# A change to a kernel

A Trainium2 kernel in raw Bass. Each change is traced through the code before it is run; then its result is given, and at the end why.

## The kernel

This version passes the check below. Parts that the changes do not touch are left out, as marked.

~~~python
from contextlib import ExitStack
import concourse.bass as bass
from concourse import mybir
F32 = mybir.dt.float32
F16 = mybir.dt.float16
U32 = mybir.dt.uint32
ALU = mybir.AluOpType
ACT = mybir.ActivationFunctionType
AX = mybir.AxisListType
P = 128
STEPS = 64
SEQS = 2
TOK = STEPS * SEQS
LAYERS = 2
LATER_CONSTS = (44, 60, 80)
EXPERTS = 8
FFNS = 1 + EXPERTS
START = 15
LAG = STEPS + 12
RING = 2 * STEPS
HALVES = 2 * STEPS
LEAD_HI, LEAD_LO = 5, 3
FIRST_SPLIT = {LEAD_HI: -2 * HALVES + 97, LEAD_LO: -2 * HALVES + 104}
BEHIND = 3
SPAN = (-10, 54)
SECOND_SPAN = (12, 54)
SECOND_ROOM = 6
SECOND_DELAY = 40
MOST, ROOM = 5, 4.9
VECTOR_FREE, VECTOR_FRONT, VECTOR_ROOM = 169, 245, 412
PASSES = dict(turned=1.2, project_v=2, project_u=2, project_b=0.6, read_out=1.6, logits=0.5)
VECTOR_NS = dict(stats_x=210, moments_x=110, normed=250, y=220, stats_y=210, moments_y=110, x=220, stats=210,
                 moments=110, low=210, top_logit=90, total=90, inv_total=90, top_probs=90, top_index=180,
                 inv_pair=80, inverse=160)
MULTIPLY_NS, GATHER_NS = 200, 275
REACH = 7
BANK_FREE = 3
EPS = 1e-5
GUARD = 1e-20
X_SCALE = 16.0
W_SCALE = 64.0
UNSCALE = 1.0 / (X_SCALE * W_SCALE)
H_SCALE = 16384.0
H_GRID = H_SCALE / 2048
ROUND = 1.5 * 2 ** 23 * H_GRID
SLOTS = 12
STATE = SEQS * SLOTS
COPIES = 4
C_STEP = 7
HI, LO = 5, 11
GATE, GATE_STEP, INVERSE = 3, 8, 8
FACTORS = (0.0, -1.0 / H_SCALE, H_SCALE / 2, 0.0, 1.0, 1.0, -1.0, 2.0 / H_SCALE, 0.0, -H_SCALE, -0.5, 0.0)
Z_SCALE = H_SCALE * W_SCALE
GATE_GUARD = 1.0 - 2.0 ** -23
PIECES = 8
# ... lines 56 to 63 left out
AT_JOIN = dict(read_out=55, x=57)
AT_FFN = dict(
# ... lines 66 to 81 left out
JOIN = dict(dve=["x"], pool=[], pe=["read_out"], act=[])
FFN_IN = dict(
    dve=["stats", "moments", "top_logit", "total", "inv_total", "top_probs",
         "top_index", "inv_pair"],
    pool=["eps", "rstd", "shift", "shifted", "exps", "probs", "pair", "guarded", "weights", "index_f",
          "first", "second", "mix"],
    pe=["turned", "logits"],
    act=["normed", "high", "full", "logits_copied"])
class Window:
    def __init__(self, n):
        self.static = n
    def parity(self, d):
        return (self.static + d) % 2
    def tile(self, d):
        return self.static + d
    def active(self, d, tiles):
        return 0 <= self.static + d < tiles
    def count(self, per, d, c, layer=0):
        return max(per * (self.static + d) + c, 0)
class Stage:
    def __init__(self, steps, sems):
        self.steps, self.sem = steps, sems
    def past(self, win, eng, step, d):
        steps = self.steps[eng]
        return win.count(len(steps), d, steps.index(step) + 1)
def macaron(nc, x, ln_g, ln_b, w_in, b_in, b_vh, b_h_row, w_h, w_out, b_out, gate_w, expert_gate,
            expert_up, expert_down, shared_gate, shared_up, shared_down, out):
    T = x.shape[1]
    TILES = T // STEPS
    F = shared_down.shape[0]
    CHUNKS = -(-F // P)
    CH = [min(P, F - c * P) for c in range(CHUNKS)]
    JOBS = FFNS * CHUNKS
    FIRST, LAST = -2, TILES + 2
    with ExitStack() as ctx:
        def sb(name, shape, dt=F32):
            return ctx.enter_context(nc.sbuf_tensor(name, shape, dt))
        def sem(name):
            return ctx.enter_context(nc.semaphore(name))
        w32 = [sb(f"w32_{g}", [P, FFNS * F]) for g in range(2)]
        w_hi = [sb(f"w_hi{g}", [P, FFNS * F], F16) for g in range(2)]
        w_lo = [sb(f"w_lo{g}", [P, FFNS * F], F16) for g in range(2)]
        wd = sb("wd", [P, JOBS, P])
        wi = sb("wi", [P, LAYERS, 2 * P])
        wh = sb("wh", [P, LAYERS, P])
# ... lines 127 to 134 left out
        bias_part = [sb(f"bias_part{n}", [P, LAYERS, P], F16) for n in range(3)]
        bias_rows = [sb(f"bias_rows{n}", [P, LAYERS, P], F16) for n in range(3)]
        factors = sb("factors", [P, SLOTS])
        bo = sb("bo", [P, LAYERS, P])
        ones = sb("ones", [P, TOK], F16)
        ident = sb("ident", [P, P])
        experts = sb("experts", [P, EXPERTS])
        minus_half = sb("minus_half", [P, 1])
        shift = sb("shift", [TOK, 1])
        euler = sb("euler", [P, EXPERTS])
        warm = sb("warm", [P, 1])
        x0 = [sb(f"x0_{q}", [TOK, P]) for q in range(2)]
        acc_a = [sb(f"acc_a{q}", [TOK, P]) for q in range(2)]
        x1 = [sb(f"x1_{q}", [TOK, P]) for q in range(2)]
        x2 = [sb(f"x2_{q}", [TOK, P]) for q in range(2)]
        acc_b = [sb(f"acc_b{q}", [TOK, P]) for q in range(2)]
        xs = [sb(f"xs{q}", [P, 2, 2 * TOK], F16) for q in range(2)]
        comb = {h: [sb(f"comb_{h}{q}", [TOK, EXPERTS]) for q in range(2)] for h in "ab"}
        silu = [sb(f"silu{q}", [P, 2 * TOK]) for q in range(2)]
        hidden = [sb(f"hidden{q}", [P, 2 * TOK]) for q in range(BEHIND)]
        y0b = [sb(f"y0b{q}", [TOK, P]) for q in range(2)]
        y1b = [sb(f"y1b{q}", [TOK, P]) for q in range(2)]
        y0 = sb("y0", [TOK, P])
        y1 = sb("y1", [TOK, P])
        hist = sb("hist", [P, (RING - LAG + 2 * (RING + RING - LAG) + STEPS) * STATE], F16)
        coef = [[sb(f"coef{l}{q}", [P, TOK, SLOTS]) for q in range(2)] for l in range(LAYERS)]
        feed = [sb(f"feed{q}", [P, LAYERS, SEQS, SLOTS]) for q in range(2)]
        wh16 = [sb(f"wh16_{n}", [P, LAYERS, P], F16) for n in ("hi", "lo")]
        wo16 = [sb(f"wo16_{n}", [P, LAYERS, P], F16) for n in ("hi", "lo")]
        u_tanh = [sb(f"u_tanh{l}", [P, TOK]) for l in range(LAYERS)]
        xn = [sb(f"xn{l}", [TOK, P]) for l in range(LAYERS)]
        xaT = [sb(f"xaT{l}", [P, TOK]) for l in range(LAYERS)]
        st = {s: sb(f"st_{s}", [TOK, 6]) for s in ("x", "y0", "y1", "fa", "fb")}
        mv = {s: sb(f"mv_{s}", [TOK, 2]) for s in ("x", "y0", "y1", "fa", "fb")}
        ve = {s: sb(f"ve_{s}", [TOK, 1]) for s in ("x", "y0", "y1", "fa", "fb")}
        rs = {s: sb(f"rs_{s}", [TOK, 1]) for s in ("x", "y0", "y1", "fa", "fb")}
        sh = {s: sb(f"sh_{s}", [TOK, 1]) for s in ("y1", "fa", "fb")}
        fn = {h: sb(f"fn_{h}", [TOK, P]) for h in "ab"}
        fT = {h: sb(f"fT_{h}", [P, TOK]) for h in "ab"}
        rt = {h: {n: sb(f"rt_{n}_{h}", [TOK, w], U32 if n == "index" else F32)
                  for n, w in dict(logits=8, top=8, shifted=8, exps=8, total=1, inv=1, probs=8,
                                   ptop=8, index=8, pair=1, guarded=1, ipair=1, weights=2,
                                   index_f=2, first=8, second=8).items()} for h in "ab"}
        zb = [[ctx.enter_context(nc.psum_tensor(f"zb{l}{q}", [P, 512], F32)) for q in range(2)]
              for l in range(LAYERS)]
        gu = [ctx.enter_context(nc.psum_tensor(f"gu{q}", [P, 2, 2 * TOK], F32)) for q in range(2)]
        dn = [ctx.enter_context(nc.psum_tensor(f"dn{q}", [P, 512], F32)) for q in range(2)]
        w_loaded = sem("w_loaded")
        gw_loaded = sem("gw_loaded")
        G_PARTS = [(0, 1), (1, 3), (3, 5), (5, 7), (7, 8), (8, 9)]
        D_PARTS = [(0, 1)] + [(e, min(e + 4, FFNS)) for e in range(1, FFNS, 4)]
        g_loaded = [sem(f"g_loaded{n}") for n in range(len(G_PARTS))]
        d_loaded = [sem(f"d_loaded{n}") for n in range(len(D_PARTS))]
        x_loaded = sem("x_loaded")
        out_stored = sem("out_stored")
        small_loaded = sem("small_loaded")
        consts_dve = sem("consts_dve")
        consts_pool = sem("consts_pool")
        rnn_hi = sem("rnn_hi")
        SMALL_LOADS = 3 + 3 * LAYERS
        RECURRENT_CONSTS = 5 + 2 + SLOTS + 6
        TOKEN_CONSTS = RECURRENT_CONSTS + 1 + 2
        POOL_CONSTS = TOKEN_CONSTS + 3 + BEHIND
        SCALED, HALF_BIAS = 2, 3
        BIAS_CONSTS, DVE_CONSTS = (11, 21), 13
# ... lines 200 to 207 left out
        silu_ready = sem("silu_ready")
        hid_ready = {h: sem(f"hid_ready_{h}") for h in "ab"}
        dn_ready = sem("dn_ready")
        acc_done = {h: sem(f"acc_done_{h}") for h in "ab"}
        def stage(name, steps):
            return Stage(steps, {e: sem(f"{name}_{e}") for e, s in steps.items() if s})
        in1, in2, join = stage("in1", IN1), stage("in2", IN2), stage("join", JOIN)
        ffn_in = {h: stage(f"ffn_in_{h}", FFN_IN) for h in "ab"}
        block = ctx.enter_context(nc.Block())
        def windows(run, first=FIRST):
            for n in range(first, LAST + 1):
                run(Window(n))
        def rnn_slot(win, k):
            g = win.static * STEPS + k // 2 - START
            return g if k % 2 == 0 and 0 <= g < T + LAG else None
        def layer_step(g, l):
            n = g - l * LAG
            return divmod(n, STEPS) if 0 <= n < T else None
        def ahead(win, k):
            for d in (1, 2):
                at = k + (2 - d) * HALVES - (SECOND_DELAY if win.tile(d) == 1 else 0)
                if win.active(d, TILES) and 0 <= at < HALVES:
                    yield at, d
        def h_count(g, l):
            return min(max(g - l * LAG, 0), T)
        def span_of(n):
            return SECOND_SPAN if n == 0 else SPAN
        tables = (IN1, AT_IN1), (IN2, AT_IN2), (JOIN, AT_JOIN), (FFN_IN, AT_FFN["a"]), (FFN_IN, AT_FFN["b"])
        taken = [0.0] * STEPS
        vector = [[0, 0] for _ in range(STEPS)]
        for stage_steps, at in tables:
            for step, passes in PASSES.items():
                if step in at:
                    taken[at[step] // 2 % STEPS] += passes
            for step in stage_steps["dve"] + (["low"] if "low" in at else []):
                vector[at[step] // 2 % STEPS][at[step] % 2] += VECTOR_NS[step.rstrip("01234567")]
        def deal(n):
            first, end = span_of(n)
            room = [ROOM - taken[slot % STEPS] for slot in range(first, end + STEPS)]
            if n == 0:
                room[:START - first] = [much + SECOND_ROOM for much in room[:START - first]]
            share = 10 * JOBS / sum(room[:end - first])
            todo = [(j, u) for j in range(JOBS + BEHIND) for u in range(10) if u not in (1, 3)]
            dealt, slot, left, used = {}, 0, room[0] * share, taken[first % STEPS]
            last = {}
            def free(unit):
                return unit[1] < 4 or unit[0] < 2 or slot >= last.get(unit[0] - 2, slot) + BANK_FREE
            while todo:
                down = todo[0][1] in (0, 2)
                size = 2 if down else 1
                ahead_of = next((unit for unit in todo if unit[1] > 3), None)
                if free(todo[0]) and left >= size - 0.5 and (used + size <= MOST or left > 4):
                    unit = todo.pop(0)
                elif left >= 0.5 and down and used + 1 <= MOST and ahead_of and free(ahead_of):
                    unit = ahead_of
                    todo.remove(unit)
                    size = 1
                else:
                    slot += 1
                    left += room[slot] * share
                    used = taken[(first + slot) % STEPS]
                    continue
                if unit[1] > 3:
                    last[unit[0]] = slot
                dealt[unit] = n * STEPS + first + slot
                left -= size
                used += size
            return dealt
        def plan():
            products, silus, multiplies = {}, {}, {h: {} for h in "ab"}
            downs, gathers = {h: {} for h in "ab"}, {h: {} for h in "ab"}
            units = {n: deal(n) for n in range(-1, TILES + 3)}
            busy = {}
            def over(slot, half=0, more=0):
                work = busy.get(slot, vector[slot % STEPS])
                front, rest = work[0] + (0 if half else more), work[1] + (more if half else 0)
                return max(0, max(VECTOR_FREE, front) + rest - VECTOR_ROOM, front - VECTOR_FRONT)
            def put(places, ns):
                slot, half = min(places, key=lambda place: over(*place, ns) - over(place[0]))
                busy.setdefault(slot, list(vector[slot % STEPS]))[half] += ns
                return 2 * slot + half
            for n, slots in units.items():
                for j in range(JOBS):
                    for p in range(6):
                        products.setdefault(slots[j, 4 + p], {}).setdefault((n, j), []).append(p)
                    made = max(slots[j, 4 + p] for p in range(6)) + 1
                    silus.setdefault(2 * made, []).append((n, j))
                    for m, h in enumerate("ab"):
                        multiplies[h].setdefault(put([(made + m, 1 - m)], MULTIPLY_NS), []).append((n, j))
                        downs[h].setdefault(2 * slots[j + BEHIND, 2 * m] + 1, []).append((n, j))
            for n, slots in units.items():
                for j in range(CHUNKS - 1, JOBS, CHUNKS):
                    slot = slots[j + BEHIND, 2]
                    for h in "ab":
                        slot += 1
                        end = slot + 1
                        if 3 <= n <= TILES + 1:
                            after, i = divmod(n * JOBS + j + 1 + CHUNKS, JOBS)
                            end = min(slot + REACH, (n + 1) * STEPS if j == JOBS - 1 else slot + REACH,
                                      units[after][i + BEHIND, 0] if after in units else slot + REACH)
                        at = put([(s, half) for s in range(slot, max(end, slot + 1)) for half in (0, 1)], GATHER_NS)
                        gathers[h].setdefault(at, []).append((n, j))
                        slot = at // 2
            return products, silus, multiplies, downs, gathers
        product_slots, silu_at, multiply_at, down_at, gather_at = plan()
        first_products = sorted((slot, j) for slot, jobs in product_slots.items() for n, j in jobs if n == -1)
        begin = [2 * next(slot for slot, i in first_products if i == j) for j in range(JOBS)]
        def jobs_at(win, k, at):
            for n, j in at.get(win.static * HALVES + k, ()):
                w = n - win.static
                if halves(win, w):
                    yield j, w, halves(win, w)
        def products_at(win, k):
            if k % 2 == 0:
                for (n, j), passes in product_slots.get(win.static * STEPS + k // 2, {}).items():
                    w = n - win.static
                    for g in range(2):
                        if halves(win, w) and [p for p in passes if p // 3 == g]:
                            yield j, w, halves(win, w), g, [p % 3 for p in passes if p // 3 == g]
        def splits_at(win, k, lead):
            for e in range(FFNS):
                for g in range(2):
                    if (FIRST_SPLIT[lead] if e == 0 else begin[max(e * CHUNKS - lead + g, 0)]) == win.static * HALVES + k:
                        yield e, g
        def wide(win, w, e):
            n = win.static + w
            return 0 <= n <= TILES or n == TILES + 1 and e < FFNS // 2 + 1
        def halves(win, w):
            return [(h, d) for h, d in (("a", w + 1), ("b", w - 3)) if win.active(d, TILES)]
        def span(on):
            return slice(0 if on[0][0] == "a" else TOK, 2 * TOK if on[-1][0] == "b" else TOK)
        def at_step(buf, t):
            return buf[:, SEQS * t:SEQS * (t + 1), :].rearrange("p s c -> p (s c)")
        def place(g, l):
            return (l * RING + (g - l * LAG) % RING) * STATE
        def states(g, on, slot):
            at = place(g, on[0])
            step = place(g, 1) - at if len(on) > 1 else STATE
            return hist[:, at:at + len(on) * step].rearrange("p (l x) -> p l x", l=len(on))[:, :, slot:STATE:SLOTS]\
                .unsqueeze(3).to_broadcast([P, len(on), SEQS, COPIES])
        cols = {"a": slice(0, TOK), "b": slice(TOK, 2 * TOK)}
        rows = [slice(e * F + c * P, e * F + c * P + CH[c]) for e in range(FFNS) for c in range(CHUNKS)]
        @block.sync
        def _(sp):
            def window(win):
                d = 2
                if win.active(d, TILES):
                    sp.wait_ge(acc_done["a"], win.count(FFNS, 0, 1))
                    sp.wait_ge(ffn_in["a"].sem["act"], ffn_in["a"].past(win, "act", "normed", d - 1))
                    for s in range(SEQS):
                        t = win.tile(d)
                        src = x[s, bass.ds(t * STEPS, STEPS), :]
                        sp.dma_start(x0[win.parity(d)][s:TOK:SEQS, :], src)\
                          .then_inc(x_loaded, 16)
                d = -3
                if win.active(d, TILES):
                    sp.wait_ge(acc_done["b"], win.count(FFNS, d, FFNS))
                    sp.wait_ge(out_stored, win.count(32, d, 0))
                    for s in range(SEQS):
                        t = win.tile(d)
                        dst = out[s, bass.ds(t * STEPS, STEPS), :]
                        sp.dma_start(dst, acc_b[win.parity(d)][s:TOK:SEQS, :])\
                          .then_inc(out_stored, 16)
# ... lines 371 to 373 left out
            def load_gate_up(n):
                a, b = G_PARTS[n]
                for g, shared, routed in ((0, shared_gate, expert_gate), (1, shared_up, expert_up)):
                    src = shared if n == 0 else routed[:, (a - 1) * F:(b - 1) * F]
                    sp.dma_start(w32[g][:, a * F:b * F], src).then_inc(g_loaded[n], 16)
            def load_down(n):
                a, b = D_PARTS[n]
                if n == 0:
# ... lines 382 to 385 left out
                    sp.dma_start(wd_v[0:CH[-1], 0, CHUNKS - 1, :], shared_down[F - CH[-1]:F, :])\
                      .then_inc(d_loaded[0], 16)
                else:
                    for c in range(CHUNKS):
                        sp.dma_start(wd_v[0:CH[c], a:b, c, :],
# ... lines 391 to 409 left out
        def _(pool):
# ... lines 411 to 413 left out
            pool.iota(experts[:], pattern=[[1, EXPERTS]], base=0, channel_multiplier=0,
                      allow_small_or_imprecise_dtypes=True).then_inc(consts_pool, 1)
            pool.wait_ge(consts_pool, 4)
            pool.affine_select(out=ident[:], in_=ident[:], compare_op=ALU.not_equal, fill=1.0,
                               base=0, pattern=[[-1, P]], channel_multiplier=1)\
                .then_inc(consts_pool, 1)
            def recurrent_consts():
                for l in range(LAYERS):
                    pool.memset(hist[:, place(l * LAG - 1, l):place(l * LAG - 1, l) + STATE], 0.0).then_inc(consts_pool, 1)
                for slot, value in enumerate(FACTORS):
                    pool.memset(factors[:, slot:slot + 1], value).then_inc(consts_pool, 1)
                for q in range(2):
                    pool.memset(feed[q][:], 0.0).then_inc(consts_pool, 1)
                pool.wait_ge(consts_pool, 5 + 2 + SLOTS + 2)
                for q in range(2):
                    for slot, value in ((4, ROUND), (5, -ROUND)):
                        pool.memset(feed[q][:, :, :, slot], value).then_inc(consts_pool, 1)
            def gate_consts(n):
                q, l = divmod(n, 2)
                pool.tensor_copy(coef[l][q][:], factors[:].unsqueeze(1).to_broadcast([P, TOK, SLOTS]))\
                    .then_inc(consts_pool, 1)
            recurrent_consts()
            gate_consts(0)
            def token_consts():
                for q in range(2):
                    pool.memset(xs[q][:, :, cols["b"]], 0.0).then_inc(consts_pool, 1)
            def idle_consts():
                for q in range(BEHIND):
                    pool.memset(hidden[q][:, cols["b"]], 0.0).then_inc(consts_pool, 1)
            def rstd(win, stg, name, d, moments, suffix=""):
                pool.wait_ge(stg.sem["dve"], stg.past(win, "dve", moments, d))
                pool.tensor_scalar(ve[name][:], mv[name][:, 1:2], EPS, None, ALU.add).then_inc(stg.sem["pool"], 1)
                pool.wait_ge(stg.sem["pool"], stg.past(win, "pool", "eps" + suffix, d))
                pool.tensor_tensor(rs[name][:], ve[name][:], minus_half[:], ALU.pow).then_inc(stg.sem["pool"], 1)
            def shift_by(win, stg, name, d, suffix=""):
                pool.wait_ge(stg.sem["pool"], stg.past(win, "pool", "rstd" + suffix, d))
                pool.tensor_scalar(sh[name][:], mv[name][:, 0:1], rs[name][:, 0:1], -1.0, ALU.mult, ALU.mult)\
                    .then_inc(stg.sem["pool"], 1)
            def route(win, h, k, d, q):
# ... lines 453 to 462 left out
                if k == at["probs"]:
                    pool.wait_ge(stg.sem["dve"], stg.past(win, "dve", "inv_total", d))
                    pool.tensor_scalar(r["probs"][:], r["exps"][:], r["inv"][:], None, ALU.mult).then_inc(stg.sem["pool"], 1)
                if k == at["pair"]:
                    pool.wait_ge(stg.sem["dve"], stg.past(win, "dve", "top_probs", d))
                    pool.tensor_tensor(r["pair"][:], r["ptop"][:, 0:1], r["ptop"][:, 1:2], ALU.add).then_inc(stg.sem["pool"], 1)
                    pool.wait_ge(stg.sem["pool"], stg.past(win, "pool", "pair", d))
                    pool.tensor_scalar(r["guarded"][:], r["pair"][:], GUARD, None, ALU.add).then_inc(stg.sem["pool"], 1)
                if k == at["mix"]:
                    pool.wait_ge(stg.sem["dve"], stg.past(win, "dve", "inv_pair", d))
# ... lines 473 to 479 left out
                    pool.wait_ge(stg.sem["pool"], stg.past(win, "pool", "second", d))
                    pool.tensor_tensor(comb[h][q][:], r["first"][:], r["second"][:], ALU.add).then_inc(stg.sem["pool"], 1)
            def in_1(win, k, d):
                at = AT_IN1
# ... lines 484 to 503 left out
            def in_2(win, k, d):
                at = AT_IN2
                if k == at["biased"]:
                    pool.wait_ge(in2.sem["dve"], in2.past(win, "dve", "y", d))
                    pool.wait_ge(in1.sem["pool"], in1.past(win, "pool", "saved", d))
                    pool.wait_ge(join.sem["dve"], join.past(win, "dve", "x", d - 2))
                    pool.tensor_tensor(y1b[win.parity(d)][:], y1[:], x1[win.parity(d)][:], ALU.add).then_inc(in2.sem["pool"], 1)
                if k == at["rstd_y"]:
                    rstd(win, in2, "y1", d, "moments_y", "_y")
                    shift_by(win, in2, "y1", d, "_y")
# ... lines 514 to 531 left out
        def _(act):
            act.wait_ge(consts_pool, 2)
            act.activation(warm[:], minus_half[:], ACT.Silu)
            def split_high(e, g):
                for n, (a, b) in enumerate(G_PARTS):
                    if e == a and g == 0:
                        act.wait_ge(g_loaded[n], 32)
                act.activation(w_hi[g][:, e * F:(e + 1) * F], w32[g][:, e * F:(e + 1) * F],
                               ACT.Copy, scale=W_SCALE).then_inc(hi_made, 1)
            def recurrent_high():
                act.wait_ge(w_loaded, 16 * 3)
                act.activation(wh16[0][:], wh[:], ACT.Copy, scale=W_SCALE).then_inc(rnn_hi, 1)
                act.activation(wo16[0][:], wo[:], ACT.Copy, scale=W_SCALE).then_inc(rnn_hi, 1)
            def drive_in(win, stg, at, l, k, d):
# ... lines 546 to 566 left out
                for n in range(2):
                    if k == at[f"gate{n}"]:
                        part = slice(n * TOK // 2, (n + 1) * TOK // 2)
                        if win.tile(d) < 2 and n == 0:
                            filled = 2 * win.tile(d) + l
                            act.wait_ge(consts_pool, TOKEN_CONSTS + filled if filled else RECURRENT_CONSTS + 1)
                        act.wait_ge(stg.sem["act"], stg.past(win, "act", "gate_tanh", d))
                        act.activation(coef[l][q][:, part, GATE::GATE_STEP],
# ... lines 575 to 593 left out
            def window(win):
                for k in range(HALVES):
# ... lines 596 to 609 left out
                    for j, w, on in jobs_at(win, k, silu_at):
                        n, c = CH[j % CHUNKS], span(on)
                        act.wait_ge(gu_ready, win.count(JOBS, w + 1, j + 1))
                        act.activation(silu[win.parity(w + j)][0:n, c], gu[win.parity(w + j)][0:n, 0, c], ACT.Silu,
                                       scale=UNSCALE).then_inc(silu_ready, 1)
# ... lines 615 to 620 left out
                    for at, d in ahead(win, k):
                        ffn_input(win, "a", at, d, zb[0][1 if win.tile(d) == 1 else win.parity(d - 1)])
            windows(window)
        @block.vector
        def _(dve):
            dve.memset(ones[:], Z_SCALE / W_SCALE).then_inc(consts_dve, 1)
            def halve():
                dve.wait_ge(small_loaded, 16 * SMALL_LOADS)
                dve.tensor_scalar(half_bu[:], bu[:], 0.5, None, ALU.mult).then_inc(consts_dve, 1)
            def biases(l, n):
                made = BIAS_CONSTS[l] - 8
# ... lines 632 to 636 left out
                if n == 1:
                    dve.tensor_scalar(part[0], bv_all[:, l, :], W_SCALE, None, ALU.mult).then_inc(consts_dve, 1)
                if n == 2:
                    dve.scalar_tensor_tensor(out=rest, in0=bv_all[:, l, :], scalar=W_SCALE, in1=part[0],
# ... lines 641 to 645 left out
                if n == 5:
                    dve.tensor_scalar(bias_rows[0][:, l, :], part[0], ident[:, 0:1], None, ALU.mult).then_inc(consts_dve, 1)
                if n in (6, 7):
                    dve.scalar_tensor_tensor(out=bias_rows[n - 5][:, l, :], in0=part[n - 5], scalar=ident[:, n - 5:n - 4],
                                             in1=bias_rows[n - 6][:, l, :], op0=ALU.mult, op1=ALU.add).then_inc(consts_dve, 1)
            def scale_in():
                dve.wait_ge(w_loaded, 16 * 3)
                dve.tensor_scalar(wi[:, :, P:2 * P], wi[:, :, P:2 * P], Z_SCALE, None, ALU.mult)\
                   .then_inc(consts_dve, 1)
            def recurrent_low():
                for n, (whole, half) in enumerate(((wh, wh16), (wo, wo16))):
                    dve.wait_ge(rnn_hi, n + 1)
                    dve.scalar_tensor_tensor(out=half[1][:], in0=whole[:], scalar=W_SCALE, in1=half[0][:],
                                             op0=ALU.mult, op1=ALU.subtract).then_inc(consts_dve, 1)
            def normalise(dst, src, name):
                return dve.tensor_scalar(dst[:], src[:], mv[name][:, 0:1], rs[name][:, 0:1],
                                         ALU.subtract, ALU.mult)
            def gate(win, stg, at, l, k, d):
                q = win.parity(d)
                for n in range(PIECES):
                    if k == at[f"inverse{n}"]:
                        part = slice(n * TOK // PIECES, (n + 1) * TOK // PIECES)
                        dve.wait_ge(stg.sem["act"], stg.past(win, "act", f"gate{2 * n // PIECES}", d))
                        dve.reciprocal(coef[l][q][:, part, INVERSE], coef[l][q][:, part, GATE]).then_inc(stg.sem["dve"], 1)
            def in_1(win, k, d):
                at = AT_IN1
                if k == at["stats_x"]:
                    dve.wait_ge(acc_done["a"], win.count(FFNS, d, FFNS))
                    dve.bn_stats(st["x"][:], acc_a[win.parity(d)][:]).then_inc(in1.sem["dve"], 1)
                if k == at["moments_x"]:
# ... lines 676 to 697 left out
            def join_x(win, k, d):
                if k == AT_JOIN["x"]:
                    dve.wait_ge(join.sem["pe"], join.past(win, "pe", "read_out", d))
                    dve.wait_ge(in2.sem["pool"], in2.past(win, "pool", "biased", d))
                    dve.scalar_tensor_tensor(out=x2[win.parity(d)][:], in0=zb[1][win.parity(d)][:, 2 * TOK:3 * TOK],
                                             scalar=1.0 / Z_SCALE, in1=y1b[win.parity(d)][:],
                                             op0=ALU.mult, op1=ALU.add).then_inc(join.sem["dve"], 1)
            def ffn_input(win, h, k, d):
                stg, r, name, at = ffn_in[h], rt[h], "f" + h, AT_FFN[h]
                src = (x0 if h == "a" else x2)[win.parity(d)]
                if k == at["stats"]:
                    if h == "a":
                        dve.wait_ge(x_loaded, win.count(32, d, 32))
                    else:
                        dve.wait_ge(join.sem["dve"], join.past(win, "dve", "x", d))
# ... lines 713 to 739 left out
            def split_low(e, g):
                dve.wait_ge(hi_made, 2 * e + g + 1)
                part = slice(e * F, (e + 1) * F)
                dve.scalar_tensor_tensor(out=w_lo[g][:, part], in0=w32[g][:, part],
                                         scalar=W_SCALE, in1=w_hi[g][:, part], op0=ALU.mult,
                                         op1=ALU.subtract).then_inc(lo_made, 1)
            def multiply(win, h, w, j):
                n, c = CH[j % CHUNKS], cols[h]
                if h == halves(win, w)[0][0]:
                    dve.wait_ge(silu_ready, win.count(JOBS, w + 1, j + 1))
                dve.scalar_tensor_tensor(out=hidden[j % BEHIND][0:n, c], in0=gu[win.parity(w + j)][0:n, 1, c],
                                         scalar=UNSCALE, in1=silu[win.parity(w + j)][0:n, c], op0=ALU.mult,
                                         op1=ALU.mult).then_inc(hid_ready[h], 1)
            def gather(win, h, w, d, e):
                acc = (acc_a if h == "a" else acc_b)[win.parity(d)]
                dve.wait_ge(dn_ready, win.count(FFNS, w + 1, e + 1))
                if e == 0:
                    if h == "a":
                        dve.wait_ge(in1.sem["pool"], in1.past(win, "pool", "saved", d - 2))
                    else:
                        dve.wait_ge(out_stored, win.count(32, d, 0))
                if e == 1:
                    dve.wait_ge(ffn_in[h].sem["pool"], ffn_in[h].past(win, "pool", "mix", d))
                dve.wait_ge(acc_done[h], win.count(FFNS, d, e))
                so_far = (x0 if h == "a" else x2)[win.parity(d)] if e == 0 else acc
                weight = 0.5 if e == 0 else comb[h][win.parity(w)][:, e - 1:e]
                dve.scalar_tensor_tensor(out=acc[:], in0=dn[win.parity(w + e)][:, cols[h]], scalar=weight,
                                         in1=so_far[:], op0=ALU.mult, op1=ALU.add).then_inc(acc_done[h], 1)
            def window(win):
                for k in range(HALVES):
# ... lines 770 to 804 left out
                    for h in "ab":
                        for j, w, on in jobs_at(win, k, multiply_at[h]):
                            for hh, d in on:
                                if hh == h:
                                    multiply(win, h, w, j)
# ... lines 810 to 816 left out
                    for at, d in ahead(win, k):
                        ffn_input(win, "a", at, d)
                    if g is not None:
                        on = [l for l in range(LAYERS) if layer_step(g + 1, l)]
                        for l in on:
                            if layer_step(g, l):
                                dve.wait_ge(h_ready[l], h_count(g, l) + 1)
                        if on:
                            h_slots = feed[(g + 1) % 2][:, on[0]:on[-1] + 1, :, 0:SLOTS:SLOTS // COPIES]
                            dve.tensor_tensor(h_slots, states(g, on, HI), states(g, on, LO), ALU.add)\
                               .then_inc(fed, 1)
            windows(window)
        @block.tensor
        def _(pe):
            pe.wait_ge(consts_pool, 5)
            def project(win, stg, at, l, k, d):
                bank = zb[l][win.parity(d)]
                if k == at["turned"]:
                    if l == 0 and win.static and win.active(d + 1, TILES):
                        pe.wait_ge(ffn_in["a"].sem["act"], ffn_in["a"].past(win, "act", "logits_copied", d + 1))
                    by = "dve" if l == 0 else "act"
                    pe.wait_ge(stg.sem[by], stg.past(win, by, "normed", d))
                    pe.transpose(bank[:, 3 * TOK:4 * TOK], xn[l][:], ident[:]).then_inc(stg.sem["pe"], 1)
                if k == at["project_v"]:
                    if win.static == 0:
                        pe.wait_ge(consts_dve, SCALED)
                    pe.wait_ge(stg.sem["act"], stg.past(win, "act", "affine", d))
                    pe.matmul(bank[:, 0:TOK], wi[:, l, P:2 * P], xaT[l][:], start=True, stop=False,
                              skip_group_check=True)
                if k == at["project_u"]:
                    pe.matmul(bank[:, TOK:2 * TOK], wi[:, l, 0:P], xaT[l][:], start=False, stop=False,
                                  skip_group_check=True)
                if k == at["project_b"]:
                    if win.tile(d) == 0:
                        pe.wait_ge(consts_dve, BIAS_CONSTS[l])
                    pe.matmul(bank[:, 0:TOK], bias_rows[2][:, l, :], ones[:], start=False, stop=True,
                              skip_group_check=True).then_inc(stg.sem["pe"], 1)
            def read_out(win, stg, at, l, k, d):
                if k == at["read_out"]:
                    q = win.parity(d)
                    if l == 0:
                        pe.wait_ge(ffn_in["b"].sem["act"], ffn_in["b"].past(win, "act", "logits_copied", d - 2))
                    pe.wait_ge(h_ready[l], win.count(STEPS, d, STEPS, l))
                    first = place(win.tile(d) * STEPS + l * LAG, l)
                    for n, (slot, w) in enumerate(((HI, 0), (HI, 1), (LO, 0))):
                        mm = pe.matmul(zb[1][q][:, 2 * TOK:3 * TOK], hist[:, first + slot:first + STEPS * STATE:SLOTS],
                                       wo16[w][:, l, :], start=(n == 0), stop=(n == 2), skip_group_check=True)
                    mm.then_inc(stg.sem["pe"], 1)
            def ffn_input(win, h, k, d, bank):
                stg, at = ffn_in[h], AT_FFN[h]
                if k == at["turned"]:
                    pe.wait_ge(stg.sem["act"], stg.past(win, "act", "normed", d))
                    pe.transpose(bank[:, 3 * TOK:4 * TOK], fn[h][:], ident[:]).then_inc(stg.sem["pe"], 1)
                if k == at["logits"]:
                    pe.wait_ge(stg.sem["act"], stg.past(win, "act", "full", d))
                    if win.static == FIRST:
                        pe.wait_ge(gw_loaded, 16)
                    pe.matmul(bank[:, 2 * TOK:2 * TOK + EXPERTS], fT[h][:], gw[:], start=True,
                                  stop=True, skip_group_check=True).then_inc(stg.sem["pe"], 1)
            def last_of(win, w, early):
                pairs = (("a", w + 1), ("b", w - 3))
                return [(h, d) for h, d in pairs
                        if win.active(d, TILES) or (early and win.static + d == TILES)]
            def gate_or_up(win, on, w, j, g, passes):
                e, ch = divmod(j, CHUNKS)
                n, q = CH[ch], win.parity(w + j)
                c = slice(0, 2 * TOK) if wide(win, w, e) else span(on)
                src = xs[win.parity(w)]
                if g == 0 and 0 in passes:
                    for h, d in last_of(win, w, j < 2):
                        pe.wait_ge(hid_ready[h], win.count(JOBS, d, j - 1))
                    if j == 0 and win.static + w == 0:
                        pe.wait_ge(consts_pool, TOKEN_CONSTS)
                    if j == 0:
                        for h, d in on:
                            pe.wait_ge(xs_low[h], win.count(1, d, 1))
                if win.static + w == -1 and 0 in passes:
                    pe.wait_ge(lo_made, 2 * e + 2)
                dst = gu[q][0:n, g, c]
                r = rows[j]
                products = ((w_hi, 0), (w_hi, 1), (w_lo, 0), (w_lo, 1))
                last = 2
                passes = [p for p in passes if p <= last]
                for p in passes:
                    part, low = products[p]
                    mm = pe.matmul(dst, part[g][:, r], src[:, low, c], start=(g == 0 and p == 0),
                                   stop=(p == last), skip_group_check=True)
                if g == 1 and last in passes:
                    mm.then_inc(gu_ready, 1)
            def down(win, on, w, j, h):
                e, ch = divmod(j, CHUNKS)
                n = CH[ch]
                first, last = ("a", "b") if win.static + w and wide(win, w, e) else (on[0][0], on[-1][0])
                if not first <= h <= last:
                    return
                if j == 0 and win.static + w == 1:
                    pe.wait_ge(consts_pool, POOL_CONSTS)
                if h == first and ch == 0:
                    for m, (a, b) in enumerate(D_PARTS):
                        if win.static + w == -1 and e == a:
                            pe.wait_ge(d_loaded[m], 16 * (2 if m == 0 else CHUNKS))
                    for hh, d in last_of(win, w, e < 2):
                        pe.wait_ge(acc_done[hh], win.count(FFNS, d, e - 1))
                for hh, d in on:
                    if hh == h:
                        pe.wait_ge(hid_ready[h], win.count(JOBS, d, j + 1))
                mm = pe.matmul(dn[win.parity(w + e)][:, cols[h]], hidden[j % BEHIND][0:n, cols[h]],
                               wd[0:n, j, :], start=(ch == 0 and h == first),
                               stop=(ch == CHUNKS - 1), skip_group_check=True)
                if ch == CHUNKS - 1 and h == last:
                    mm.then_inc(dn_ready, 1)
            def window(win):
                for k in range(HALVES):
                    g = rnn_slot(win, k)
                    for l in range(LAYERS):
                        if g is not None and layer_step(g, l):
                            d, t = layer_step(g, l)
                            if t == 0:
                                stg = (in1, in2)[l]
                                pe.wait_ge(stg.sem["act"], stg.past(Window(d), "act", "gate_tanh", 0))
                                if g == 0:
                                    pe.wait_ge(consts_dve, DVE_CONSTS)
                                    pe.wait_ge(consts_pool, RECURRENT_CONSTS)
                            if g - l * LAG:
                                pe.wait_ge(h_ready[l], h_count(g, l))
                            z = zb[l][d % 2][:, SEQS * t:SEQS * (t + 1)]
                            for n, (slot, w) in enumerate(((HI, 0), (HI, 1), (LO, 0))):
                                mm = pe.matmul(z, wh16[w][:, l, :], hist[:, place(g - 1, l) + slot:place(g - 1, l) + STATE:SLOTS],
                                               start=False, stop=(n == 2), skip_group_check=True)
                            mm.then_inc(z_ready[l], 1)
                    for j, w, on, branch, passes in products_at(win, k):
                        gate_or_up(win, on, w, j, branch, passes)
                    for h in "ab":
                        for j, w, on in jobs_at(win, k, down_at[h]):
                            down(win, on, w, j, h)
                    if win.active(0, TILES):
                        project(win, in1, AT_IN1, 0, k, 0)
                    if win.active(-1, TILES):
                        read_out(win, in2, AT_IN2, 0, k, -1)
                        project(win, in2, AT_IN2, 1, k, -1)
                    if win.active(-2, TILES):
                        read_out(win, join, AT_JOIN, 1, k, -2)
                        ffn_input(win, "b", k, -2, zb[1][win.parity(-2)])
                    for at, d in ahead(win, k):
                        ffn_input(win, "a", at, d, zb[0][1 if win.tile(d) == 1 else win.parity(d - 1)])
            windows(window)
def kernel(**inputs):
    import numpy as np
    import concourse.bacc as bacc
    from concourse.bass_utils import run_bass_kernel_spmd
    a = {k: np.asarray(v) for k, v in inputs.items()}
    b_in = a["L0_attn_b_in"]
    D = b_in.shape[1] // 2
    def turned(w):
        return w.transpose(2, 0, 1).reshape(w.shape[2], -1)
    arrays = dict(
        x=a["L0_attn_x"],
# ... lines 974 to 982 left out
    )
    nc = bacc.Bacc("TRN2", target_bir_lowering=False, num_devices=1)
    args, maps = [], {}
    for name, v in arrays.items():
        maps[name] = np.ascontiguousarray(v)
        args.append(nc.dram_tensor(name, v.shape, mybir.dt.from_np(v.dtype), kind="ExternalInput").ap())
    args.append(nc.dram_tensor("out", a["L0_attn_x"].shape, F32, kind="ExternalOutput").ap())
    macaron(nc, *args)
    r = run_bass_kernel_spmd(nc, [maps], core_ids=[0])
    return r.results[0]["out"]
~~~

## The check

Each version is built for the chip and then run in the instruction-level simulator with its race detector on. The run must end, and the outputs must be finite and agree with the reference within bounds. A version can fail by a data race, a semaphore race, a deadlock, NaN or inf, wrong values, a read of memory that it has not written, or a refusal by the build. The simulator fills memory that was never written with NaN and refuses most reads of bytes that still belong to an earlier tile.

## Change 1, to the kernel above

~~~diff
--- before.py
+++ after.py
@@ -249,9 +249,11 @@
             share = 10 * JOBS / sum(room[:end - first])
             todo = [(j, u) for j in range(JOBS + BEHIND) for u in range(10) if u not in (1, 3)]
             dealt, slot, left, used = {}, 0, room[0] * share, taken[first % STEPS]
-            last = {}
+            last, begun = {}, False
             def free(unit):
-                return unit[1] < 4 or unit[0] < 2 or slot >= last.get(unit[0] - 2, slot) + BANK_FREE
+                if unit[1] != 4 or unit[0] < 2 or unit[0] - 2 not in last:
+                    return True
+                return slot >= last[unit[0] - 2] + BANK_FREE + (0 if begun else 1)
             while todo:
                 down = todo[0][1] in (0, 2)
                 size = 2 if down else 1
@@ -265,13 +267,14 @@
                 else:
                     slot += 1
                     left += room[slot] * share
-                    used = taken[(first + slot) % STEPS]
+                    used, begun = taken[(first + slot) % STEPS], False
                     continue
                 if unit[1] > 3:
                     last[unit[0]] = slot
                 dealt[unit] = n * STEPS + first + slot
                 left -= size
                 used += size
+                begun = True
             return dealt
         def plan():
             products, silus, multiplies = {}, {}, {h: {} for h in "ab"}
@@ -294,7 +297,7 @@
                     silus.setdefault(2 * made, []).append((n, j))
                     for m, h in enumerate("ab"):
                         multiplies[h].setdefault(put([(made + m, 1 - m)], MULTIPLY_NS), []).append((n, j))
-                        downs[h].setdefault(2 * slots[j + BEHIND, 2 * m] + 1, []).append((n, j))
+                        downs[h].setdefault(2 * slots[j + BEHIND, 2 * m], []).append((n, j))
             for n, slots in units.items():
                 for j in range(CHUNKS - 1, JOBS, CHUNKS):
                     slot = slots[j + BEHIND, 2]
@@ -304,7 +307,7 @@
                         if 3 <= n <= TILES + 1:
                             after, i = divmod(n * JOBS + j + 1 + CHUNKS, JOBS)
                             end = min(slot + REACH, (n + 1) * STEPS if j == JOBS - 1 else slot + REACH,
-                                      units[after][i + BEHIND, 0] if after in units else slot + REACH)
+                                      units[after][i + BEHIND, 0] - 1 if after in units else slot + REACH)
                         at = put([(s, half) for s in range(slot, max(end, slot + 1)) for half in (0, 1)], GATHER_NS)
                         gathers[h].setdefault(at, []).append((n, j))
                         slot = at // 2
@@ -944,11 +947,11 @@
                                 mm = pe.matmul(z, wh16[w][:, l, :], hist[:, place(g - 1, l) + slot:place(g - 1, l) + STATE:SLOTS],
                                                start=False, stop=(n == 2), skip_group_check=True)
                             mm.then_inc(z_ready[l], 1)
-                    for j, w, on, branch, passes in products_at(win, k):
-                        gate_or_up(win, on, w, j, branch, passes)
                     for h in "ab":
                         for j, w, on in jobs_at(win, k, down_at[h]):
                             down(win, on, w, j, h)
+                    for j, w, on, branch, passes in products_at(win, k):
+                        gate_or_up(win, on, w, j, branch, passes)
                     if win.active(0, TILES):
                         project(win, in1, AT_IN1, 0, k, 0)
                     if win.active(-1, TILES):
~~~

### Trace

1. The hunks in order.
- `free` gates only unit 4 of a job. It needs `last[j-2] + 3` if something was dealt in the slot, else `+ 4`.
- `begun` is cleared at each new slot and set by a deal.
- `downs` move from half-slot `2s + 1` to `2s` (banks `dn`, buffers `hidden`).
- The gather bound `end` drops by one slot.
- In PE's `window`, `down` is issued before `gate_or_up` (banks `gu`, semaphores `hid_ready`, `acc_done`, `gu_ready`).

2. Can `unit[0] - 2 not in last` let a job in early? `todo` is sorted by job, and both `todo[0]` and `ahead_of` take units above 3 in order. All six products of j-2 are therefore dealt before unit 4 of j, so the key exists for j >= 2. Dropping the gate on units 5 to 9 changes nothing, because unit 4 precedes them and `last[j-2]` is then final. This closes.

3. Does down-before-products create a cycle within a slot? `down` of j sits at unit (j+3, 0), which becomes the head only after job j+2's products. Job j+2 starts at `last[j] + 3` or later, so the down is at made + 2 or later, with made = last + 1. The multiplies lie at `(made + m, 1 - m)`: half-slots 2·made + 1 and 2·made + 2. The down's `hid_ready` wait thus refers to earlier DVE work, unless the vector engine is itself held up. Closed by `hid_ready[h], win.count(JOBS, d, j + 1)`.

4. Is `hidden[j % BEHIND]` overwritten too early? The multiply of j+3 follows `gu_ready` of j+3, set by its last product. In a shared slot the down now precedes that product. The Trainium skill's TensorE page says matmuls start and complete in program order, so the new order in a slot is the tighter one.

5. Do `dn` starts still come first? Within one k the loop takes "a" before "b", and `start=(ch == 0 and h == first)` falls on "a" wherever "a" is issued. The other `dn` bank serves the next FFN, and `acc_done` guards reuse. The gather bound moves earlier along with the down. Nothing fails here.

6. How many jobs are there? F is not printed. `gu[win.parity(w + j)]` alternates banks across windows only if JOBS is odd: job 0 of n uses bank n mod 2 and waits `win.count(JOBS, d, j - 1)`, which covers the previous window only up to job JOBS-2. That job must have the same bank, so n-1+JOBS-2 ≡ n and JOBS is odd. With JOBS = 9·CHUNKS, CHUNKS is odd. `d_loaded[m], 16 * (2 if m == 0 else CHUNKS)` gives the shared weights two loads, with a last chunk apart from the others, so CHUNKS is above 1. CHUNKS = 3 and JOBS = 27 follow; 5 would mean 45 jobs in the second span.

7. What room does `deal(0)` have? `SECOND_SPAN = (12, 54)`: 42 slots. Each room is near 4.9 less `taken`, and the first `START - first` = 3 slots get 6 more. The AT tables are partly left out. By the values in PASSES the taken total is about 18 for the whole window, so the sum is 206 to 224 and `share` is 270/sum, about 1.2 to 1.3. A normal slot adds about 6 units, the first three about 13.

8. The old loop, in slots relative to 12.
- Slot 0: left 13.7, job 0's ten units go in, since `left > 4` allows more than MOST.
- Slot 1: job 1 goes in, last[1] = 1, and the downs before job 2 follow.
- Job 2 needs slot 0 + 3 = 3, job 3 needs 1 + 3 = 4, job 4 needs 6, job 5 needs 7.
- Job 26 comes at 39, absolute slot 51. This is below 54, where n = 1 starts (`64 - 10`). The passing schedule fits with about three slots to spare.

9. The new loop, same start.
- Slot 1 ends with job 2's downs dealt, or slot 2 deals them. The head is then (2, 4).
- Slot 3: `begun` is False and `todo[0][1]` is 4, so `down` is False and nothing can be dealt to set `begun`. The test is 3 >= 0 + 3 + 1, false, so the `else` branch runs.
- Slot 4: left is about 29, job 2 is dealt; then job 3's downs; then job 3 (4 >= 1 + 3, begun); then job 4's downs, left about 9.
- Slot 7: the head is (4, 4), not begun, 7 >= 4 + 4 is false. Slot 8: jobs 4 and 5.

Each pair now takes 4 slots. Four slots bring about 23 units against 20 used, so `left` does not run out and the downs are always dealt beforehand. `begun` therefore cannot rescue the next pair.

10. The last trip: jobs 2m and 2m+1 are at relative slot 4m for m >= 1. Job 24 and job 25 are at 48, job 26 at 52: absolute 60, 60 and 64. The `room` list has 42 + 64 = 106 entries, so no index error stops it; phantom jobs 27 to 29 lie near 56.

11. Does n = 1 wait for n = 0? Its deal is independent and starts at absolute slot 54; jobs 0 and 1 skip the gate (`unit[0] < 2`). Its first slots hold the size-2 phantom downs of job 0 and then its products, so job 0's first product is at about 54 or 55. At that point n = 0 has issued jobs only up to about 21, since pair 10 is at 12 + 40 = 52 and pair 11 is at 56.

12. PE at that product runs `pe.wait_ge(hid_ready[h], win.count(JOBS, d, j - 1))` from `last_of`. For n = 1, h = "a", d = w + 1 and j = 0 the value is 27·2 - 1 = 53: jobs 0 to 26 of n = -1 and 0 to 25 of n = 0. `last_of` includes this with TILES of 2 or more (2 is admitted by `early`).

The increments for jobs 22 to 25 come from multiplies, which wait on `silu_ready`, which waits on `gu_ready`, which waits on their matmuls. Those stand later in the same PE stream, at slots 56 and 60. PE cannot pass its own wait, so the cycle closes on PE itself, whatever the other engines do.

13. Could a smaller shift save it? Absolute 54 against the old 51 tolerates about three added slots, and step 9 adds thirteen. The exact `taken` values do not matter at that margin.

14. Weighing: moving the downs and the gather bound looks sound. The extra slot in `free`, met at each pair of the compressed window 0, pushes its jobs past the start of window 1, and PE then waits for products it has yet to issue. It would hold on every schedule, given 27 jobs and at least two tiles. The forecast is a hang; the leftover doubt is that F and the AT tables are unprinted.

Verdict before the run: it deadlocks (chance of passing: 17 in 100).

### Result

The version deadlocked.

~~~text
DeadlockException: Deadlock detected!
simulate(): machine quiescent with 29 timeline(s) still parked — deadlock:
  core 0 I-102: parked on SemWait { wait: SyncWait { sync_type: semaphore, id: 133, ant_name: Some("acc_done_a"), wait_mode: sem_ge_imm, wait_value: Some(19), wait_reg: None }, receive_overhead_ns: 0 }
  core 0 I-1653: parked on SemWait { wait: SyncWait { sync_type: semaphore, id: 119, ant_name: Some("z_ready0"), wait_mode: sem_ge_imm, wait_value: Some(42), wait_reg: None }, receive_overhead_ns: 8 }
  core 0 I-20250: parked on SemWait { wait: SyncWait { sync_type: semaphore, id: 130, ant_name: Some("hid_ready_a"), wait_mode: sem_ge_imm, wait_value: Some(53), wait_reg: None }, receive_overhead_ns: 12 }
[cut]
~~~

## Trying a fix

Steps 9 to 12 found it: I-20250 is parked on `hid_ready_a` at 53, PE's wait in step 12 for job 0 of window 1. The extra slot must go for the compressed window 0 only, where it overruns; other windows can keep it.

~~~diff
--- before.py
+++ after.py
@@ -254,5 +254,5 @@
                 if unit[1] != 4 or unit[0] < 2 or unit[0] - 2 not in last:
                     return True
-                return slot >= last[unit[0] - 2] + BANK_FREE + (0 if begun else 1)
+                return slot >= last[unit[0] - 2] + BANK_FREE + (0 if begun or n == 0 else 1)
             while todo:
                 down = todo[0][1] in (0, 2)
~~~

With `n == 0` exempt, window 0 is dealt as in the passing kernel, so job 25 is issued before window 1 starts. Its moved downs still follow their multiplies by slots. The risk is drift in the 64-slot windows, which keep the extra slot: a backlog there allows about two jobs per four slots against a mean near 4.7, so it should recover. Left-out AT values could still upset a boundary or a gather. Chance of passing: 83 in 100.

The patched version passed the check.

The pass confirms that, without the extra slot in window 0, PE's wait no longer precedes products it needs; the patched version was not run on a chip. The patch cures the fault. It gives up the spare slot in window 0, while other windows and the moved downs keep the change. No run tested those hunks alone. `unit[0] < 2` still leaves jobs 0 and 1 of every window ungated, another place for spacing across windows.

## Why change 1 failed

The rule is the code's: an in-order queue must not wait for work that it issues later. The same wait stands in the passing kernel, where the 3-slot gate let the unit budget place window 0's jobs before window 1 reached it. A chip would hang too: the Trainium skill's hang page names unsatisfiable semaphore waits (not run).

The trace in hindsight. The forecast was right. Steps 9 to 12 decided it. The parked `z_ready0` 42 belongs to g = 41, slot 56, so PE likely stopped at slot 55, near the slot that step 11 gives. The value 53 alone would also fit the `down` of job 25 of window 0, which waits for `win.count(JOBS, d, j + 1)`. That down comes after job 25's products, at slot 60 by step 10, and PE would have passed slot 56 by then, so the parked `z_ready0` rules it out.

Step 8 is false in "Job 26 comes at 39". It drops the budget: `share` spreads 270 units over 42 slots, and job 26's first product is about the 265th, so it likely falls near slot 41, absolute 53. Its "about three slots to spare" and step 13's "old 51", "three" and "thirteen" inherit this; the margin was a slot or two, and about eleven slots are added, still far too many.

Step 10's "27 to 29 lie near 56" is off for job 27, which pairs with job 26 at 52.

Step 7 rests on left-out AT tables, and step 6's CHUNKS = 3 on a guess; 53 and 19 support 27 jobs and nine FFNs. Which job was missing is not printed.

Steps 12 and 14 are wrong that two tiles suffice for PE's wait. With TILES of 2, `halves` is empty for n = 1 (tiles 2 and -2), so `products_at` yields nothing and the wait is never issued; this wait of PE's takes at least three tiles. The run had more: Sync's 19 is `win.count(FFNS, 0, 1)` at window 2, reached only if tile 4 is active.

To carry over. When a schedule generator's spacing rule changes, recompute the slots, the most compressed window first. Check that an in-order queue issues every job that one of its waits counts on before it reaches that wait.
